# Attention pass: V projection folded into the score slots, on the transpose and output PSUM banks, with QK stores, inverse-sum spreading and next-entry LayerNorm turns rescheduled

A Trainium2 kernel in raw Bass, reviewed for correctness before it was run.

## The reference

~~~python
import numpy as np
import jax
import jax.numpy as jnp
def _softmax(x, axis=-1):
    return jax.nn.softmax(x, axis=axis)
def _gelu(x):
    return jax.nn.gelu(x, approximate=True)
def _silu(x):
    return jax.nn.silu(x)
def _sigmoid(x):
    return jax.nn.sigmoid(x)
def _layernorm(x, axis=-1, eps=1e-05):
    m = jnp.mean(x, axis=axis, keepdims=True)
    v = jnp.var(x, axis=axis, keepdims=True)
    return (x - m) / jnp.sqrt(v + eps)
def _scatter_add(tgt, idx, src, axis=0):
    return tgt.at[idx].add(src)
def _segment_sum(src, seg, n):
    return jax.ops.segment_sum(src, seg, n)
kernel_name = 'mk_seq_preln_d1_jaxref_r2_c3366b'
def setup_inputs(seed: int=0):
    np.random.seed(seed)
    _w = jnp.asarray
    def _L0_attn_setup():
        import jax, jax.numpy as jnp
        import numpy as np
        RSQRT2 = 2 ** (-0.5)
        B, S, D_IN = (2, 2048, 512)
        H, D_HEAD = (8, 64)
        QK_DIM = H * D_HEAD
        V_DIM = H * D_HEAD
        OUT_DIM = D_IN
        LN_EPS = 1e-05
        def _layernorm(y, gamma, beta):
            mu = jnp.mean(y, axis=-1, keepdims=True)
            var = jnp.mean(jnp.square(y - mu), axis=-1, keepdims=True)
            return (y - mu) * jax.lax.rsqrt(var + LN_EPS) * gamma + beta
        key = jax.random.key(seed)
        ks = jax.random.split(key, 8)
        def lecun(k, fan_in, shape):
            return jax.random.normal(k, shape, dtype=jnp.float32) * (1.0 / np.sqrt(fan_in))
        return {'x': jax.random.normal(ks[0], (B, S, D_IN), dtype=jnp.float32), 'W_qk': lecun(ks[1], D_IN, (D_IN, 2 * QK_DIM)), 'b_qk': jnp.zeros((2 * QK_DIM,), jnp.float32), 'W_v': lecun(ks[2], D_IN, (D_IN, V_DIM)), 'b_v': jnp.zeros((V_DIM,), jnp.float32), 'W_out': lecun(ks[3], V_DIM, (V_DIM, OUT_DIM)), 'b_out': jnp.zeros((OUT_DIM,), jnp.float32), 'ln_gamma': jnp.ones((OUT_DIM,), jnp.float32), 'ln_beta': jnp.zeros((OUT_DIM,), jnp.float32)}
    _L0_attn_in = _L0_attn_setup()
    def _L0_ffn_setup():
        import jax, jax.numpy as jnp
        import numpy as np
        DIM = 512
        def _reference_tuple_inner(x, W_r, W_k, W_v, mu_r, mu_k):
            B, T, C = x.shape
            x_prev = jnp.concatenate([jnp.zeros((B, 1, C), x.dtype), x[:, :-1, :]], axis=1)
            xr = mu_r * x + (1.0 - mu_r) * x_prev
            xk = mu_k * x + (1.0 - mu_k) * x_prev
            r = jax.nn.sigmoid(jnp.einsum('btc,dc->btd', xr, W_r))
            k = jnp.einsum('btc,dc->btd', xk, W_k)
            k_act = jnp.square(jax.nn.relu(k))
            out = r * jnp.einsum('btc,dc->btd', k_act, W_v)
            new_state = x[:, -1, :]
            return (out, new_state)
        key = jax.random.key(seed)
        ks = jax.random.split(key, 6)
        B, T, C = (8, 1024, DIM)
        x = jax.random.normal(ks[0], (B, T, C), dtype=jnp.float32)
        s = 1.0 / np.sqrt(C)
        W_r = jax.random.uniform(ks[1], (C, C), jnp.float32, -s, s)
        W_k = jax.random.uniform(ks[2], (C, C), jnp.float32, -s, s)
        W_v = jax.random.uniform(ks[3], (C, C), jnp.float32, -s, s)
        mu_r = jax.random.uniform(ks[4], (C,), jnp.float32)
        mu_k = jax.random.uniform(ks[5], (C,), jnp.float32)
        return {'x': x, 'W_r': W_r, 'W_k': W_k, 'W_v': W_v, 'mu_r': mu_r, 'mu_k': mu_k}
    _L0_ffn_in = _L0_ffn_setup()
    _d = {'L0_attn_x': _L0_attn_in['x'], 'L0_attn_W_qk': _L0_attn_in['W_qk'], 'L0_attn_b_qk': _L0_attn_in['b_qk'], 'L0_attn_W_v': _L0_attn_in['W_v'], 'L0_attn_b_v': _L0_attn_in['b_v'], 'L0_attn_W_out': _L0_attn_in['W_out'], 'L0_attn_b_out': _L0_attn_in['b_out'], 'L0_attn_ln_gamma': _L0_attn_in['ln_gamma'], 'L0_attn_ln_beta': _L0_attn_in['ln_beta'], 'L0_ffn_W_r': _L0_ffn_in['W_r'], 'L0_ffn_W_k': _L0_ffn_in['W_k'], 'L0_ffn_W_v': _L0_ffn_in['W_v'], 'L0_ffn_mu_r': _L0_ffn_in['mu_r'], 'L0_ffn_mu_k': _L0_ffn_in['mu_k']}
    _x0 = _d['L0_attn_x']
    _d['L0_attn_x'] = jax.random.normal(jax.random.fold_in(jax.random.key(seed), 1), (8, 1024, 512), dtype=_x0.dtype)
    del _x0
    return _d
def reference(L0_attn_x, L0_attn_W_qk, L0_attn_b_qk, L0_attn_W_v, L0_attn_b_v, L0_attn_W_out, L0_attn_b_out, L0_attn_ln_gamma, L0_attn_ln_beta, L0_ffn_W_r, L0_ffn_W_k, L0_ffn_W_v, L0_ffn_mu_r, L0_ffn_mu_k):
    def _L0_attn_ref(x, W_qk, b_qk, W_v, b_v, W_out, b_out, ln_gamma, ln_beta):
        import jax, jax.numpy as jnp
        import numpy as np
        RSQRT2 = 2 ** (-0.5)
        B, S, D_IN = (2, 2048, 512)
        H, D_HEAD = (8, 64)
        QK_DIM = H * D_HEAD
        V_DIM = H * D_HEAD
        OUT_DIM = D_IN
        LN_EPS = 1e-05
        def _layernorm(y, gamma, beta):
            mu = jnp.mean(y, axis=-1, keepdims=True)
            var = jnp.mean(jnp.square(y - mu), axis=-1, keepdims=True)
            return (y - mu) * jax.lax.rsqrt(var + LN_EPS) * gamma + beta
        b, s, _ = x.shape
        scale = D_HEAD ** (-0.5)
        qk = x @ W_qk + b_qk
        qk = qk.reshape(b, s, H, D_HEAD, 2)
        q, k = (qk[..., 0], qk[..., 1])
        v = (x @ W_v + b_v).reshape(b, s, H, D_HEAD)
        sim = jnp.einsum('bihd,bjhd->bhij', q, k) * scale
        attn = jax.nn.softmax(sim, axis=-1)
        o = jnp.einsum('bhij,bjhd->bihd', attn, v)
        o = o.reshape(b, s, V_DIM)
        y = _layernorm(o @ W_out + b_out, ln_gamma, ln_beta)
        return (y + x) * RSQRT2
    def _L0_ffn_ref(x, W_r, W_k, W_v, mu_r, mu_k):
        import jax, jax.numpy as jnp
        import numpy as np
        DIM = 512
        def _reference_tuple_inner(x, W_r, W_k, W_v, mu_r, mu_k):
            B, T, C = x.shape
            x_prev = jnp.concatenate([jnp.zeros((B, 1, C), x.dtype), x[:, :-1, :]], axis=1)
            xr = mu_r * x + (1.0 - mu_r) * x_prev
            xk = mu_k * x + (1.0 - mu_k) * x_prev
            r = jax.nn.sigmoid(jnp.einsum('btc,dc->btd', xr, W_r))
            k = jnp.einsum('btc,dc->btd', xk, W_k)
            k_act = jnp.square(jax.nn.relu(k))
            out = r * jnp.einsum('btc,dc->btd', k_act, W_v)
            new_state = x[:, -1, :]
            return (out, new_state)
        return _reference_tuple_inner(x, W_r, W_k, W_v, mu_r, mu_k)[0]
    x = L0_attn_x
    x = x + _L0_attn_ref(_layernorm(x, axis=-1), L0_attn_W_qk, L0_attn_b_qk, L0_attn_W_v, L0_attn_b_v, L0_attn_W_out, L0_attn_b_out, L0_attn_ln_gamma, L0_attn_ln_beta)
    x = x + _L0_ffn_ref(_layernorm(x, axis=-1), L0_ffn_W_r, L0_ffn_W_k, L0_ffn_W_v, L0_ffn_mu_r, L0_ffn_mu_k)
    return x
_drawn_inputs = setup_inputs
def setup_inputs(seed=0):
    import zlib
    import numpy as np
    out = dict(_drawn_inputs(seed))
    spreads = {'L0_attn_b_qk': (0.0, 0.493),
     'L0_attn_b_v': (0.0, 0.1),
     'L0_attn_b_out': (0.0, 0.1),
     'L0_attn_ln_gamma': (1.0, 0.2),
     'L0_attn_ln_beta': (0.0, 0.1)}
    factors = {'L0_ffn_W_r': 5.355, 'L0_ffn_mu_r': 8.0}
    for name, (base, spread) in spreads.items():
        noise = np.random.default_rng([zlib.crc32(name.encode()), seed]).standard_normal(out[name].shape)
        drawn = base * np.exp(spread * noise) if base else spread * noise
        out[name] = jnp.asarray(drawn.astype(out[name].dtype))
    for name, factor in factors.items():
        out[name] = (out[name] * factor).astype(out[name].dtype)
    return out
~~~

## The kernel before

This version passed the check below.

Parts that the change does not touch are left out, as marked.

~~~python
from contextlib import ExitStack
import concourse.bass as bass
from concourse import mybir
F32 = mybir.dt.float32
F32R = mybir.dt.float32r
ALU = mybir.AluOpType
ACT = mybir.ActivationFunctionType
AX_X = mybir.AxisListType.X
P = 128
B, T, C = 8, 1024, 512
HEADS, DH = 8, 64
KC = C // P
TT = T // P
HALF = T // 2
SLOTS = HEADS * TT
LAST_SLOT = SLOTS + 6
XHAT_TURNS = [56, 57, 59, 60, 61, 62, 63, 64]
QUAD = 4
EPS = 1e-5
RSQRT2 = 2.0 ** -0.5
SCALE = DH ** -0.5
def f32(ap):
    return ap.bitcast(F32)
def query_tile(r):
    return r // 2 + (TT // 2) * (r % 2)
def attention_pass(nc, x, w_qk, b_qk, w_v, b_v, o_scratch, ln1_stats, ident):
    with ExitStack() as ctx:
        def sb(name, shape, dt=F32):
            return ctx.enter_context(nc.sbuf_tensor(name, shape, dt))
        def sem(name):
            return ctx.enter_context(nc.semaphore(name))
# ... lines 32 to 53 left out
        bn6 = sb("bn6", [P, TT, 6])
        mean_var = sb("mean_var", [P, TT, 2])
        rstd = sb("rstd", [P, TT])
        neg_half = sb("neg_half", [P, TT])
        eps = sb("eps", [P, TT])
        wqk_raw = probsT[:, 0].rearrange("p a b c -> p (a b c)").rearrange("p (k h d s) -> p k h d s", k=KC, h=HEADS, s=2)
        wv_raw = probsT[:, 1].rearrange("p a b c -> p (a b c)")[:, 0:KC * C].rearrange("p (k n) -> p k n", k=KC)
        ps_scores = [ctx.enter_context(nc.psum_tensor(f"ps_scores{i}", [P, T], F32)) for i in range(2)]
        ps_turnA = ctx.enter_context(nc.psum_tensor("ps_turnA", [P, 4, P], F32))
        ps_turnB = ctx.enter_context(nc.psum_tensor("ps_turnB", [P, 4, P], F32))
        ps_o = ctx.enter_context(nc.psum_tensor("ps_o", [P, HALF], F32))
        ps_misc = ctx.enter_context(nc.psum_tensor("ps_misc", [P, HALF], F32))
        misc4 = ps_misc[:, :].rearrange("p (k n) -> p k n", k=KC)
        w_in = sem("w_in")
        w_split = sem("w_split")
        x_in = [sem(f"x_in{i}") for i in range(4)]
        bn_done = sem("bn_done")
        bn_step = sem("bn_step")
        eps_done = sem("eps_done")
        rstd_done = sem("rstd_done")
        half_set = sem("half_set")
        xhat_done = sem("xhat_done")
        xhatT_done = sem("xhatT_done")
        xT_hi_done = sem("xT_hi_done")
        xT_lo_done = sem("xT_lo_done")
# ... lines 79 to 101 left out
        with nc.Block() as block:
            @block.sync
            def _(sp):
                sp.dma_start(wqk_raw, w_qk.rearrange("(k p) (h d s) -> p k h d s", p=P, h=HEADS, s=2)).then_inc(w_in, 16)
                sp.dma_start(wv_raw, w_v.rearrange("(k p) n -> p k n", p=P)).then_inc(w_in, 16)
                bqk_view = b_qk.rearrange("(h d s) -> s d h", h=HEADS, s=2)
                for s in range(2):
                    sp.dma_start(bqk[s * DH:(s + 1) * DH, :], bqk_view[s], allow_slow_non_contiguous=True).then_inc(w_in, 16)
                sp.dma_start(bv[:, :], b_v.rearrange("(o n) -> o n", o=1).broadcast_to([P, C])).then_inc(w_in, 16)
                def load_x(b, i):
                    sp.dma_start(xb[:, 2 * i:2 * i + 2, :], x_tiles[b][:, 2 * i:2 * i + 2, :]).then_inc(x_in[i], 16)
# ... lines 113 to 116 left out
                def store_o(b, h):
                    sp.wait_ge(o_done, 8 * b + h + 1)
                    for half in range(2):
                        sp.dma_start(o_scratch[b][half, h, :, :],
                                     oT[h % 2][half * DH:(half + 1) * DH, :]).then_inc(oT_free[h % 2], 16)
                for i in range(4):
                    load_x(0, i)
                copy_k(0, 0)
                def entry(b, last):
                    for h in range(HEADS + 1):
                        if h == 0 and not last:
# ... lines 128 to 139 left out
                for i in range(2):
                    sp.wait_ge(oT_free[i], 16 + 128 * B)
            @block.gpsimd
            def _(pool):
# ... lines 144 to 150 left out
                def rstd_of(b):
                    pool.wait_ge(bn_done, b + 1)
                    pool.tensor_tensor(rstd[:, :], mean_var[:, :, 1], eps[:, :], ALU.add).then_inc(eps_done, 1)
                    pool.wait_ge(eps_done, b + 1)
                    pool.tensor_tensor(rstd[:, :], rstd[:, :], neg_half[:, :], ALU.pow).then_inc(rstd_done, 1)
# ... lines 156 to 159 left out
            def _(dve):
                for i in range(2):
                    dve.memset(oT[i][:, :], 0.0).then_inc(oT_free[i], 16)
                dve.wait_ge(w_in, 80)
                steps = 0
                for kc in range(KC):
                    for s, scale in enumerate((SCALE, 1.0)):
                        raw = wqk_raw[:, kc, :, :, s]
                        dve.tensor_scalar(wqk_hi[:, kc, :, s, :], raw, scale, None, ALU.mult).then_inc(w_split, 1)
                        steps += 1
                        dve.wait_ge(w_split, steps)
                        dve.scalar_tensor_tensor(wqk_lo[:, kc, :, s, :], raw, scale, f32(wqk_hi[:, kc, :, s, :]),
                                                 ALU.mult, ALU.subtract).then_inc(w_split, 1)
                        steps += 1
                dve.tensor_copy(wv_hi[:, :, :], wv_raw).then_inc(w_split, 1)
                dve.tensor_scalar(bqk[0:DH, :], bqk[0:DH, :], SCALE, None, ALU.mult).then_inc(w_split, 1)
                dve.wait_ge(w_split, steps + 2)
                dve.tensor_tensor(wv_lo[:, :, :], wv_raw, f32(wv_hi[:, :, :]), ALU.subtract).then_inc(w_split, 1)
                def stats(b, t):
                    dve.wait_ge(x_in[t // 2], 16 * b + 16)
                    dve.bn_stats(bn6[:, t, :], xb[:, t, :]).then_inc(bn_step, 1)
                def aggregate():
                    for t in range(TT):
                        ins = dve.bn_aggr(mean_var[:, t, :], bn6[:, t, :])
                    ins.then_inc(bn_done, 1)
                def keep_stats(b):
                    dve.wait_ge(rstd_done, b + 1)
                    dve.tensor_copy(ln1_stats[:, bass.ds(b * TT, TT), 0], mean_var[:, :, 0])
                    dve.tensor_copy(ln1_stats[:, bass.ds(b * TT, TT), 1], rstd[:, :]).then_inc(stats_kept, 1)
                def normalise(b, t):
                    if t >= 2:
                        dve.wait_ge(xhatT_done, 8 * b + t - 1)
                    dve.tensor_scalar(xhat[t % 2][:, :], xb[:, t, :], mean_var[:, t, 0:1], rstd[:, t:t + 1],
                                      ALU.subtract, ALU.mult).then_inc(xhat_done, 1)
                def store_xT_lo(b, t):
                    dve.wait_ge(xT_hi_done, 8 * b + t + 1)
                    cols = slice(t * P, (t + 1) * P)
                    dve.tensor_tensor(xT_lo[:, :, cols], misc4, f32(xT_hi[:, :, cols]),
                                      ALU.subtract).then_inc(xT_lo_done, 1)
                def store_qk_lo(b, h, half):
                    dve.wait_ge(qk_hi_done, 16 * b + 2 * h + half + 1)
                    cols = slice(half * HALF, (half + 1) * HALF)
                    i = h % 2
                    dve.scalar_tensor_tensor(q_hilo[i][DH:P, cols], ps_misc[0:DH, :], bqk[0:DH, h:h + 1],
                                             f32(q_hilo[i][0:DH, cols]), ALU.add, ALU.subtract)
                    dve.scalar_tensor_tensor(k_lolo[i][DH:P, cols], ps_misc[DH:P, :], bqk[DH:P, h:h + 1],
                                             f32(k_hihi[i][DH:P, cols]), ALU.add, ALU.subtract).then_inc(qk_lo_done, 1)
                for t in range(TT):
                    stats(0, t)
                dve.wait_ge(bn_step, TT)
                aggregate()
                keep_stats(0)
                for t in range(TT):
                    normalise(0, t)
                    if t >= 1:
                        store_xT_lo(0, t - 1)
                store_xT_lo(0, TT - 1)
                for half in range(2):
                    store_qk_lo(0, 0, half)
                def entry(b, last):
                    for t in range(TT):
                        dve.wait_ge(v_done, 8 * b + t + 1)
                        dve.tensor_tensor(v[:, t, :], ps_scores[t // 2 % 2][:, t % 2 * HALF:(t % 2 + 1) * HALF],
                                          bv[:, :], ALU.add).then_inc(v_stored, 1)
                    for n in range(LAST_SLOT + 1):
                        h, r = n // TT, n % TT
                        if r == 6 and h >= 1:
                            dve.wait_ge(pv_done, 8 * b + h)
                            dve.wait_ge(inv_stored, 8 * b + h)
                            dve.wait_ge(oT_free[(h - 1) % 2], 128 * b + 16 + 32 * ((h - 1) // 2))
                            dve.tensor_tensor(oT[(h - 1) % 2][:, :], ps_o[:, :], inv_cols[:, :],
                                              ALU.mult).then_inc(o_done, 1)
                        if n == 6 * TT and not last:
                            dve.wait_ge(bn_step, 8 * b + 16)
                        if n < SLOTS:
                            dve.wait_ge(scores_done, 64 * b + n + 1)
                            dve.tensor_reduce(neg_max[:, h % 2, r:r + 1], ps_scores[n % 2][:, :], AX_X, ALU.max,
                                              negate=True).then_inc(max_done, 1)
                        if 2 <= n < SLOTS + 2:
                            m = n - 2
                            dve.wait_ge(turnB_done, 64 * b + m + 1)
                            dve.tensor_copy(probsT[:, m // QUAD % 2, 4:8, m % 2, m % QUAD // 2 * P:(m % QUAD // 2 + 1) * P],
                                            ps_turnB[:, :, :]).then_inc(turnB_stored, 1)
                        if r == 1 and h >= 1:
                            dve.wait_ge(exp_done, 64 * b + 8 * h)
                            dve.reciprocal(row_inv[:, (h - 1) % 2, :], row_sum[:, (h - 1) % 2, :]).then_inc(recip_done, 1)
                            dve.wait_ge(recip_done, 8 * b + h)
                            dve.tensor_copy(inv_wide[:, (h - 1) % 2, :, :],
                                            row_inv[:, (h - 1) % 2, :].unsqueeze(2).broadcast_to([P, TT, DH])).then_inc(inv_done, 1)
                        if r in (2, 5) and h < HEADS - 1:
                            store_qk_lo(b, h + 1, r // 3)
                        if r in (2, 5) and h == HEADS and not last:
                            store_qk_lo(b + 1, 0, r // 3)
                        if not last:
                            if h == 5:
                                stats(b + 1, r)
                            if h == 6 and r == 0:
                                aggregate()
                            if h == 6 and r == 5:
                                keep_stats(b + 1)
                            if h == 6 and r >= 6:
                                normalise(b + 1, r - 6)
                            if n - 1 in XHAT_TURNS:
                                t = XHAT_TURNS.index(n - 1)
                                store_xT_lo(b + 1, t)
                                if t + 2 < TT:
                                    normalise(b + 1, t + 2)
                with dve.Fori(0, B - 1) as b:
                    entry(b, False)
                entry(B - 1, True)
            @block.scalar
            def _(act):
                def store_xT_hi(b, t):
                    act.wait_ge(xhatT_done, 8 * b + t + 1)
                    act.activation(xT_hi[:, :, t * P:(t + 1) * P], misc4, ACT.Copy).then_inc(xT_hi_done, 1)
                def store_qk_hi(b, h, half):
                    act.wait_ge(qk_done, 16 * b + 2 * h + half + 1)
                    cols = slice(half * HALF, (half + 1) * HALF)
                    i = h % 2
                    act.activation(q_hilo[i][0:DH, cols], ps_misc[0:DH, :], ACT.Identity, bias=bqk[0:DH, h:h + 1])
                    act.activation(k_hihi[i][DH:P, cols], ps_misc[DH:P, :], ACT.Identity,
                                   bias=bqk[DH:P, h:h + 1]).then_inc(qk_hi_done, 1)
                for t in range(TT):
                    store_xT_hi(0, t)
                for half in range(2):
                    store_qk_hi(0, 0, half)
                def entry(b, last):
                    for n in range(LAST_SLOT + 1):
                        h, r = n // TT, n % TT
                        if 1 <= n <= SLOTS:
                            m = n - 1
                            act.wait_ge(max_done, 64 * b + m + 1)
                            if m >= 3:
                                act.wait_ge(turnB_done, 64 * b + m - 2)
                            act.activation(probs[m % 3][:, :], ps_scores[m % 2][:, :], ACT.Exp,
                                           bias=neg_max[:, m // TT % 2, m % TT:m % TT + 1],
                                           accum_out=row_sum[:, m // TT % 2, m % TT:m % TT + 1]).then_inc(exp_done, 1)
                        if r == 3 and h >= 1:
                            act.wait_ge(inv_turned, 8 * b + h)
                            if h >= 2:
                                act.wait_ge(o_done, 8 * b + h - 1)
                            act.activation(inv_cols[:, :], ps_misc[:, :], ACT.Copy).then_inc(inv_stored, 1)
                        if 2 <= n < SLOTS + 2:
                            m = n - 2
                            act.wait_ge(turnA_done, 64 * b + m + 1)
                            act.activation(probsT[:, m // QUAD % 2, 0:4, m % 2, m % QUAD // 2 * P:(m % QUAD // 2 + 1) * P],
                                           ps_turnA[:, :, :], ACT.Copy).then_inc(turnA_stored, 1)
                        if r in (2, 5) and h < HEADS - 1:
                            store_qk_hi(b, h + 1, r // 3)
                        if r in (2, 5) and h == HEADS and not last:
                            store_qk_hi(b + 1, 0, r // 3)
                        if not last and n - 1 in XHAT_TURNS:
                            store_xT_hi(b + 1, XHAT_TURNS.index(n - 1))
                with act.Fori(0, B - 1) as b:
                    entry(b, False)
                entry(B - 1, True)
            @block.tensor
            def _(pe):
                def turn_xhat(b, t):
                    pe.wait_ge(xhat_done, 8 * b + t + 1)
                    for k in range(KC):
                        ins = pe.transpose(misc4[:, k, :], xhat[t % 2][:, k * P:(k + 1) * P], ident[:, :])
                    ins.then_inc(xhatT_done, 1)
                def project_qk(b, h, half, parts):
                    cols = slice(half * HALF, (half + 1) * HALF)
                    prods = [(w, xt, kc) for kc in range(KC) for w, xt in ((wqk_lo, xT_hi), (wqk_hi, xT_lo), (wqk_hi, xT_hi))]
                    for part in parts:
                        for n in range(6 * part, 6 * part + 6):
                            w, xt, kc = prods[n]
                            ins = pe.matmul(ps_misc[:, :], w[:, kc, h, :, :].rearrange("p s d -> p (s d)"), xt[:, kc, cols],
                                            start=(n == 0), stop=(n == 11))
                    if 1 in parts:
                        ins.then_inc(qk_done, 1)
                def misc_free_of_qk(b, h, half):
                    pe.wait_ge(qk_hi_done, 16 * b + 2 * h + half + 1)
                    pe.wait_ge(qk_lo_done, 16 * b + 2 * h + half + 1)
                def misc_free_of_xhat(b, t):
                    pe.wait_ge(xT_hi_done, 8 * b + t + 1)
                    pe.wait_ge(xT_lo_done, 8 * b + t + 1)
                pe.wait_ge(ident_set, 2)
                for t in range(TT):
                    if t >= 1:
                        misc_free_of_xhat(0, t - 1)
                    turn_xhat(0, t)
                misc_free_of_xhat(0, TT - 1)
                pe.wait_ge(w_split, 4 * KC + 3)
                project_qk(0, 0, 0, (0, 1))
                misc_free_of_qk(0, 0, 0)
                project_qk(0, 0, 1, (0, 1))
                def scores(b, n):
                    h, r = n // TT, n % TT
                    if r == 0:
                        pe.wait_ge(qk_lo_done, 16 * b + 2 * h + 2)
                        pe.wait_ge(k_copied[h % 2], 128 * b + 32 * (h // 2) + 32)
                    if n >= 2:
                        pe.wait_ge(exp_done, 64 * b + n - 1)
                    tile = slice(query_tile(r) * P, (query_tile(r) + 1) * P)
                    for half in range(2):
                        cols = slice(half * HALF, (half + 1) * HALF)
                        for i, k in enumerate((k_lolo, k_hihi)):
                            ins = pe.matmul(ps_scores[n % 2][:, cols], q_hilo[h % 2][:, tile], k[h % 2][:, cols],
                                            start=(i == 0), stop=(i == 1))
                    ins.then_inc(scores_done, 1)
                def turn_probs(b, m):
                    pe.wait_ge(exp_done, 64 * b + m + 1)
                    for ps, first, stored, done in ((ps_turnA, 0, turnA_stored, turnA_done),
# ... lines 366 to 368 left out
                        for j in range(4):
                            ins = pe.transpose(ps[:, j, :], probs[m % 3][:, (first + j) * P:(first + j + 1) * P], ident[:, :])
                        ins.then_inc(done, 1)
                def p_at_v(b, quad, part):
                    h, q2 = quad // 2, quad % 2
                    if part == 0:
                        pe.wait_ge(turnA_stored, 64 * b + QUAD * quad + QUAD)
                        pe.wait_ge(turnB_stored, 64 * b + QUAD * quad + QUAD)
                        if q2 == 0 and h >= 1:
                            pe.wait_ge(o_done, 8 * b + h)
                    for jt in (2 * part, 2 * part + 1):
                        for half in range(2):
                            ins = pe.matmul(ps_o[half * DH:(half + 1) * DH, q2 * 2 * P:(q2 + 1) * 2 * P],
                                            v[:, jt, h * DH:(h + 1) * DH], probsT[:, quad % 2, jt, half, :],
                                            start=(jt == 0), stop=(jt == TT - 1))
                    if part == 3 and q2 == 1:
                        ins.then_inc(pv_done, 1)
                def spread_inv(b, h):
                    pe.wait_ge(inv_done, 8 * b + h + 1)
                    for m in range(4):
                        cols = inv_wide[:, h % 2, 2 * m:2 * m + 2, :].rearrange("p r d -> p (r d)")
                        ins = pe.transpose(ps_misc[:, m * P:(m + 1) * P], cols, ident[:, :])
                    ins.then_inc(inv_turned, 1)
                def entry(b, last):
                    for t in range(TT):
                        if t >= 4:
                            pe.wait_ge(v_stored, 8 * b + t - 3)
                        out = ps_scores[t // 2 % 2][:, t % 2 * HALF:(t % 2 + 1) * HALF]
                        prods = [(xt, w, kc) for kc in range(KC) for xt, w in ((xT_lo, wv_hi), (xT_hi, wv_lo), (xT_hi, wv_hi))]
                        for i, (xt, w, kc) in enumerate(prods):
                            ins = pe.matmul(out, xt[:, kc, t * P:(t + 1) * P], w[:, kc, :], start=(i == 0), stop=(i == 11))
                        ins.then_inc(v_done, 1)
                    pe.wait_ge(v_stored, 8 * b + TT)
                    for n in range(LAST_SLOT):
                        h, r = n // TT, n % TT
                        if n < SLOTS:
                            scores(b, n)
                        if 2 <= n < SLOTS + 2:
                            turn_probs(b, n - 2)
                        if n >= 6:
                            p_at_v(b, (n - 6) // QUAD, (n - 6) % QUAD)
                        if r == 2 and h >= 1:
                            if h == HEADS - 1 and not last:
                                misc_free_of_xhat(b + 1, 1)
                            elif h < HEADS - 1:
                                misc_free_of_qk(b, h + 1, 0)
                            elif not last:
                                misc_free_of_qk(b + 1, 0, 0)
                            spread_inv(b, h - 1)
                        if h < HEADS - 1:
                            if r == 0:
                                misc_free_of_qk(b, h, 1)
                                project_qk(b, h + 1, 0, (0,))
                            if r == 1:
                                project_qk(b, h + 1, 0, (1,))
                            if r == 3:
                                misc_free_of_qk(b, h + 1, 0)
                                if h >= 1:
                                    pe.wait_ge(inv_stored, 8 * b + h)
                                project_qk(b, h + 1, 1, (0,))
                            if r == 4:
                                project_qk(b, h + 1, 1, (1,))
                        if not last and n in XHAT_TURNS:
                            t = XHAT_TURNS.index(n)
                            if t == 0:
                                misc_free_of_qk(b, h, 1)
                            else:
                                misc_free_of_xhat(b + 1, t - 1)
                            if t == 2:
                                pe.wait_ge(inv_stored, 8 * b + h)
                            turn_xhat(b + 1, t)
                        if h == HEADS and not last:
                            if r == 1:
                                misc_free_of_xhat(b + 1, TT - 1)
                                project_qk(b + 1, 0, 0, (0, 1))
                            if r == 3:
                                pe.wait_ge(inv_stored, 8 * b + h)
                                project_qk(b + 1, 0, 1, (0,))
                            if r == 4:
                                project_qk(b + 1, 0, 1, (1,))
                with pe.Fori(0, B - 1) as b:
                    entry(b, False)
                entry(B - 1, True)
def mix_pass(nc, x, o_scratch, w_out, b_out, gamma, beta, w_r, w_k, w_v, mu_r, mu_k, out, ln1_stats, ident):
    with ExitStack() as ctx:
        def sb(name, shape, dt=F32):
            return ctx.enter_context(nc.sbuf_tensor(name, shape, dt))
        def sem(name):
            return ctx.enter_context(nc.semaphore(name))
        CHUNK = T // 2
        NT = CHUNK // P
        CHUNKS = B * 2
        NAMES = ("out", "r", "k", "v")
# ... lines 462 to 492 left out
        bank = [ctx.enter_context(nc.psum_tensor(f"bank{i}", [P, C], F32)) for i in range(8)]
# ... lines 494 to 550 left out
        with nc.Block() as block:
            @block.sync
            def _(sp):
# ... lines 554 to 564 left out
                load(0)
                def step(g, par, first, second):
                    if first and not (isinstance(g, int) and g == CHUNKS - 1):
                        sp.wait_ge(o_lo_done, g + 1)
# ... lines 569 to 577 left out
            def _(pool):
# ... lines 579 to 581 left out
                pool.wait_ge(small_set, 2)
                def step(g, par, first, second):
                    if first:
                        pool.wait_ge(bn_y, g + 1)
                        pool.tensor_tensor(rstd_y[:, :], mv_y[:, :, 1], eps[:, :], ALU.add).then_inc(eps_step, 1)
                        pool.wait_ge(eps_step, 2 * g + 3)
                        pool.tensor_tensor(rstd_y[:, :], rstd_y[:, :], neg_half[:, :], ALU.pow).then_inc(rstd_y_done, 1)
                        for t in range(NT):
                            pool.wait_ge(res_act, 4 * g + t + 1)
                            pool.tensor_tensor(xc[:, t, :], xc[:, t, :], bet[:, :], ALU.add).then_inc(res_done, 1)
                        pool.wait_ge(bn_2, g + 1)
                        pool.tensor_tensor(rstd_2[:, :], mv_2[:, :, 1], eps[:, :], ALU.add).then_inc(eps_step, 1)
                        pool.wait_ge(eps_step, 2 * g + 4)
                        pool.tensor_tensor(rstd_2[:, :], rstd_2[:, :], neg_half[:, :], ALU.pow).then_inc(rstd_2_done, 1)
                    if second:
                        for t in range(NT):
                            pool.wait_ge(rkv_done, 4 * g - 3 + t)
                            pool.tensor_tensor(gate[:, t, :], gate[:, t, :], x2[1 - par][:, t, :],
                                               ALU.add).then_inc(sum_done, 1)
                over_steps(pool, step)
            @block.vector
            def _(dve):
                dve.wait_ge(w_in[4], 80)
                dve.tensor_scalar(gam[:, :], gam[:, :], RSQRT2, None, ALU.mult).then_inc(small_set, 1)
                dve.tensor_scalar(bet[:, :], bet[:, :], RSQRT2, None, ALU.mult).then_inc(small_set, 1)
                for n in "kr":
                    dve.tensor_scalar(mu1[n][:, :], mu[n][:, :], -1.0, 1.0, ALU.mult, ALU.add).then_inc(small_set, 1)
                dve.memset(lnT[:, :, 0:1], 0.0).then_inc(small_set, 1)
                dve.wait_ge(w_in[0], 16)
# ... lines 611 to 620 left out
                def residual_scales(g):
                    dve.tensor_scalar(xs[:, :, 0], ln1_stats[:, bass.ds(g * NT, NT), 1], RSQRT2, None,
                                      ALU.mult).then_inc(xs_step, 1)
                    dve.tensor_copy(st1[:, :, 0], ln1_stats[:, bass.ds(g * NT, NT), 0]).then_inc(xs_step, 1)
                    dve.wait_ge(xs_step, 3 * g + 2)
                    dve.scalar_tensor_tensor(xs[:, :, 1], st1[:, :, 0], -1.0, xs[:, :, 0], ALU.mult,
                                             ALU.mult).then_inc(xs_step, 1)
                    dve.wait_ge(xs_step, 3 * g + 3)
                    dve.tensor_scalar(xs[:, :, 0], xs[:, :, 0], 1.0, None, ALU.add).then_inc(xs_done, 1)
                def split_o(g):
                    dve.wait_ge(o_hi_done, g + 1)
                    dve.tensor_tensor(o_lo[:, :, :], o_raw[:, :, :], f32(o_hi[:, :, :]), ALU.subtract).then_inc(o_lo_done, 1)
                def store_y(g, t):
                    dve.wait_ge(y_done, 4 * g + t + 1)
                    dve.tensor_tensor(y[:, t, :], ps_y[t % 2][:, :], bo[:, :], ALU.add).then_inc(y_stored, 1)
                    dve.wait_ge(y_stored, 4 * g + t + 1)
                    dve.bn_stats(bn6[:, t, :], y[:, t, :]).then_inc(bn_step, 1)
                def aggregate(mv, done):
                    for t in range(NT):
                        ins = dve.bn_aggr(mv[:, t, :], bn6[:, t, :])
                    ins.then_inc(done, 1)
                def residual(g, par, t):
                    dve.scalar_tensor_tensor(y[:, t, :], y[:, t, :], mv_y[:, t, 0:1], gam[:, :], ALU.subtract,
                                             ALU.mult).then_inc(t1_done, 1)
                    dve.wait_ge(res_done, 4 * g + t + 1)
                    dve.wait_ge(t1_done, 4 * g + t + 1)
                    dve.scalar_tensor_tensor(x2[par][:, t, :], y[:, t, :], rstd_y[:, t:t + 1], xc[:, t, :], ALU.mult,
                                             ALU.add).then_inc(x2_done, 1)
                    dve.wait_ge(x2_done, 4 * g + t + 1)
                    dve.bn_stats(bn6[:, t, :], x2[par][:, t, :]).then_inc(bn2_step, 1)
                def activation_lo(f, d):
                    dve.wait_ge(act_hi_done, 4 * f + d + 1)
                    dve.tensor_tensor(relu[:, d % 2, :], relu[:, d % 2, :], relu[:, d % 2, :], ALU.mult).then_inc(sq_done, 1)
                    dve.wait_ge(sq_done, 4 * f + d + 1)
                    dve.tensor_tensor(act_lo[:, d, :], relu[:, d % 2, :], f32(act_hi[:, d, :]),
                                      ALU.subtract).then_inc(act_lo_done, 1)
                def gated(f, t):
                    dve.wait_ge(kv_done, 4 * f + t + 1)
                    dve.wait_ge(gate_done, 4 * f + t + 1)
                    dve.tensor_tensor(gate[:, t, :], ps_v[t % 2][:, :], gate[:, t, :], ALU.mult).then_inc(rkv_done, 1)
                def mix(g, n):
                    for kc in range(KC):
                        dve.wait_ge(before_done[n], 4 * g + kc + 1)
                        dve.scalar_tensor_tensor(mixed[:, kc, :], lnT[:, kc, 1:CHUNK + 1], mu[n][:, kc:kc + 1],
                                                 mixed[:, kc, :], ALU.mult, ALU.add).then_inc(mixed_done[n], 1)
                    for kc in range(KC):
                        dve.wait_ge(m_hi_done[n], 4 * g + kc + 1)
# ... lines 668 to 670 left out
                split_o(0)
                def step(g, par, first, second):
                    f = g - 1
                    if first:
# ... lines 675 to 697 left out
                    if first:
# ... lines 699 to 703 left out
                        for t in range(NT):
                            dve.tensor_scalar(y[:, t, :], x2[par][:, t, :], mv_2[:, t, 0:1], rstd_2[:, t:t + 1],
                                              ALU.subtract, ALU.mult).then_inc(ln2_done, 1)
                    if second:
                        for t in range(NT):
# ... lines 709 to 714 left out
            def _(act):
                for i, n in enumerate(("r", "k", "v")):
                    for kc in range(KC):
                        u = KC * i + kc
                        act.wait_ge(w_turned, u + 1)
                        act.activation(hi[n][:, kc, :], bank[u % 8][:, :], ACT.Copy).then_inc(w_hi_done, 1)
                def split_o(g):
                    act.wait_ge(o_in, 16 * g + 16)
                    act.activation(o_hi[:, :, :], o_raw[:, :, :], ACT.Copy).then_inc(o_hi_done, 1)
                def mix_before(g, n, kc):
                    act.activation(mixed[:, kc, :], lnT[:, kc, 0:CHUNK], ACT.Copy,
                                   scale=mu1[n][:, kc:kc + 1]).then_inc(before_done[n], 1)
                def mix_hi(g, n, kc):
                    act.wait_ge(mixed_done[n], 4 * g + kc + 1)
                    act.activation(m_hi[n][:, kc, :], mixed[:, kc, :], ACT.Copy).then_inc(m_hi_done[n], 1)
                act.wait_ge(wo_split, 2)
                split_o(0)
                def step(g, par, first, second):
                    f = g - 1
                    if first:
# ... lines 735 to 754 left out
                    if first:
                        for t in range(NT):
# ... lines 757 to 759 left out
                            act.activation(lnT[:, :, 1 + t * P:1 + (t + 1) * P],
                                           ps_y[t % 2][:, :].rearrange("p (k n) -> p k n", k=KC),
                                           ACT.Copy).then_inc(lnT_done, 1)
                        act.wait_ge(lnT_done, 4 * g + 4)
                        for kc in range(KC):
# ... lines 765 to 774 left out
            def _(pe):
                for i, n in enumerate(("r", "k", "v")):
                    pe.wait_ge(w_in[i + 1], 16)
                    for kc in range(KC):
# ... lines 779 to 781 left out
                        for d in range(KC):
                            ins = pe.transpose(bank[u % 8][:, d * P:(d + 1) * P], raw[n][:, d, kc * P:(kc + 1) * P],
                                               ident[:, :])
                        ins.then_inc(w_turned, 1)
                pe.wait_ge(w_lo_done, 3 * KC)
                def product(out, a_hi, a_lo, b_hi, b_lo, a_cols, b_cols, done):
# ... lines 788 to 832 left out
def seq_preln_block(nc, x, w_qk, b_qk, w_v, b_v, w_out, b_out, gamma, beta, w_r, w_k, w_v2, mu_r, mu_k, out):
    with ExitStack() as ctx:
        ident = ctx.enter_context(nc.sbuf_tensor("ident", [P, P], F32))
        ln1_stats = ctx.enter_context(nc.sbuf_tensor("ln1_stats", [P, B * TT, 2], F32))
        o_scratch = nc.dram_tensor("o_scratch", [B, 2, HEADS, DH, HALF], F32, kind="Internal").ap()
        attention_pass(nc, x, w_qk, b_qk, w_v, b_v, o_scratch, ln1_stats, ident)
        mix_pass(nc, x, o_scratch, w_out, b_out, gamma, beta, w_r, w_k, w_v2, mu_r, mu_k, out, ln1_stats, ident)
_INS = ["L0_attn_x", "L0_attn_W_qk", "L0_attn_b_qk", "L0_attn_W_v", "L0_attn_b_v", "L0_attn_W_out", "L0_attn_b_out",
        "L0_attn_ln_gamma", "L0_attn_ln_beta", "L0_ffn_W_r", "L0_ffn_W_k", "L0_ffn_W_v", "L0_ffn_mu_r", "L0_ffn_mu_k"]
def kernel(**inputs):
# ... lines 843 to 848 left out
    for name in _INS:
        a = _np.ascontiguousarray(inputs[name])
        arrays[f"in_{name}_dram"] = a
        args.append(nc.dram_tensor(f"in_{name}_dram", a.shape, _mybir.dt.from_np(a.dtype), kind="ExternalInput").ap())
    args.append(nc.dram_tensor("out_dram", [B, T, C], F32, kind="ExternalOutput").ap())
# ... lines 854 to 857 left out
~~~

## The change

The V projection no longer runs as a block before the score slots. Its eight tiles are spread over slots 0 to 5, using `ps_turnA`, `ps_turnB` and `ps_o` while those banks are idle, so the score banks can start at once. The QK projection is cut into smaller pieces, its stores move to slots 3 and 6 of each head, and the spreading of the inverse row sums and the next entry's transposes move to match. On DVE and ACT, the QK stores and the stores of the next entry's transposes, which free `ps_misc`, are placed ahead of the probability copies.

~~~diff
--- before.py
+++ after.py
@@ -13,9 +13,12 @@
 TT = T // P
 HALF = T // 2
 SLOTS = HEADS * TT
 LAST_SLOT = SLOTS + 6
-XHAT_TURNS = [56, 57, 59, 60, 61, 62, 63, 64]
+XHAT_TURNS = [56, 57, 58, 59, 61, 62, 63, 64]
+V_SLOTS = [0, 0, 1, 1, 2, 3, 4, 5]
+QK_STORES = [3, 6]
+NEXT_QK_STORES = [66, 70]
 QUAD = 4
 EPS = 1e-5
 RSQRT2 = 2.0 ** -0.5
 SCALE = DH ** -0.5
@@ -62,8 +65,10 @@
         ps_turnA = ctx.enter_context(nc.psum_tensor("ps_turnA", [P, 4, P], F32))
         ps_turnB = ctx.enter_context(nc.psum_tensor("ps_turnB", [P, 4, P], F32))
         ps_o = ctx.enter_context(nc.psum_tensor("ps_o", [P, HALF], F32))
         ps_misc = ctx.enter_context(nc.psum_tensor("ps_misc", [P, HALF], F32))
+        v_banks = [ps_turnA[:, :, :].rearrange("p a b -> p (a b)"), ps_turnB[:, :, :].rearrange("p a b -> p (a b)")] * 2
+        v_banks = v_banks[0:3] + [ps_o[:, :]] * 5
         misc4 = ps_misc[:, :].rearrange("p (k n) -> p k n", k=KC)
         w_in = sem("w_in")
         w_split = sem("w_split")
         x_in = [sem(f"x_in{i}") for i in range(4)]
@@ -216,41 +221,30 @@
                 store_xT_lo(0, TT - 1)
                 for half in range(2):
                     store_qk_lo(0, 0, half)
                 def entry(b, last):
-                    for t in range(TT):
-                        dve.wait_ge(v_done, 8 * b + t + 1)
-                        dve.tensor_tensor(v[:, t, :], ps_scores[t // 2 % 2][:, t % 2 * HALF:(t % 2 + 1) * HALF],
-                                          bv[:, :], ALU.add).then_inc(v_stored, 1)
                     for n in range(LAST_SLOT + 1):
                         h, r = n // TT, n % TT
-                        if r == 6 and h >= 1:
-                            dve.wait_ge(pv_done, 8 * b + h)
-                            dve.wait_ge(inv_stored, 8 * b + h)
-                            dve.wait_ge(oT_free[(h - 1) % 2], 128 * b + 16 + 32 * ((h - 1) // 2))
-                            dve.tensor_tensor(oT[(h - 1) % 2][:, :], ps_o[:, :], inv_cols[:, :],
-                                              ALU.mult).then_inc(o_done, 1)
                         if n == 6 * TT and not last:
                             dve.wait_ge(bn_step, 8 * b + 16)
                         if n < SLOTS:
                             dve.wait_ge(scores_done, 64 * b + n + 1)
                             dve.tensor_reduce(neg_max[:, h % 2, r:r + 1], ps_scores[n % 2][:, :], AX_X, ALU.max,
                                               negate=True).then_inc(max_done, 1)
-                        if 2 <= n < SLOTS + 2:
-                            m = n - 2
-                            dve.wait_ge(turnB_done, 64 * b + m + 1)
-                            dve.tensor_copy(probsT[:, m // QUAD % 2, 4:8, m % 2, m % QUAD // 2 * P:(m % QUAD // 2 + 1) * P],
-                                            ps_turnB[:, :, :]).then_inc(turnB_stored, 1)
+                        for t in range(TT):
+                            if V_SLOTS[t] == n:
+                                dve.wait_ge(v_done, 8 * b + t + 1)
+                                dve.tensor_tensor(v[:, t, :], v_banks[t], bv[:, :], ALU.add).then_inc(v_stored, 1)
                         if r == 1 and h >= 1:
                             dve.wait_ge(exp_done, 64 * b + 8 * h)
                             dve.reciprocal(row_inv[:, (h - 1) % 2, :], row_sum[:, (h - 1) % 2, :]).then_inc(recip_done, 1)
                             dve.wait_ge(recip_done, 8 * b + h)
                             dve.tensor_copy(inv_wide[:, (h - 1) % 2, :, :],
                                             row_inv[:, (h - 1) % 2, :].unsqueeze(2).broadcast_to([P, TT, DH])).then_inc(inv_done, 1)
-                        if r in (2, 5) and h < HEADS - 1:
-                            store_qk_lo(b, h + 1, r // 3)
-                        if r in (2, 5) and h == HEADS and not last:
-                            store_qk_lo(b + 1, 0, r // 3)
+                        if r in QK_STORES and h < HEADS - 1:
+                            store_qk_lo(b, h + 1, QK_STORES.index(r))
+                        if n in NEXT_QK_STORES and not last:
+                            store_qk_lo(b + 1, 0, NEXT_QK_STORES.index(n))
                         if not last:
                             if h == 5:
                                 stats(b + 1, r)
                             if h == 6 and r == 0:
@@ -263,8 +257,19 @@
                                 t = XHAT_TURNS.index(n - 1)
                                 store_xT_lo(b + 1, t)
                                 if t + 2 < TT:
                                     normalise(b + 1, t + 2)
+                        if 2 <= n < SLOTS + 2:
+                            m = n - 2
+                            dve.wait_ge(turnB_done, 64 * b + m + 1)
+                            dve.tensor_copy(probsT[:, m // QUAD % 2, 4:8, m % 2, m % QUAD // 2 * P:(m % QUAD // 2 + 1) * P],
+                                            ps_turnB[:, :, :]).then_inc(turnB_stored, 1)
+                        if r == 5 and h >= 1:
+                            dve.wait_ge(pv_done, 8 * b + h)
+                            dve.wait_ge(inv_stored, 8 * b + h)
+                            dve.wait_ge(oT_free[(h - 1) % 2], 128 * b + 16 + 32 * ((h - 1) // 2))
+                            dve.tensor_tensor(oT[(h - 1) % 2][:, :], ps_o[:, :], inv_cols[:, :],
+                                              ALU.mult).then_inc(o_done, 1)
                 with dve.Fori(0, B - 1) as b:
                     entry(b, False)
                 entry(B - 1, True)
             @block.scalar
@@ -278,8 +283,13 @@
                     i = h % 2
                     act.activation(q_hilo[i][0:DH, cols], ps_misc[0:DH, :], ACT.Identity, bias=bqk[0:DH, h:h + 1])
                     act.activation(k_hihi[i][DH:P, cols], ps_misc[DH:P, :], ACT.Identity,
                                    bias=bqk[DH:P, h:h + 1]).then_inc(qk_hi_done, 1)
+                def store_inv(b, h):
+                    act.wait_ge(inv_turned, 8 * b + h)
+                    if h >= 2:
+                        act.wait_ge(o_done, 8 * b + h - 1)
+                    act.activation(inv_cols[:, :], ps_misc[:, :], ACT.Copy).then_inc(inv_stored, 1)
                 for t in range(TT):
                     store_xT_hi(0, t)
                 for half in range(2):
                     store_qk_hi(0, 0, half)
@@ -293,24 +303,23 @@
                                 act.wait_ge(turnB_done, 64 * b + m - 2)
                             act.activation(probs[m % 3][:, :], ps_scores[m % 2][:, :], ACT.Exp,
                                            bias=neg_max[:, m // TT % 2, m % TT:m % TT + 1],
                                            accum_out=row_sum[:, m // TT % 2, m % TT:m % TT + 1]).then_inc(exp_done, 1)
-                        if r == 3 and h >= 1:
-                            act.wait_ge(inv_turned, 8 * b + h)
-                            if h >= 2:
-                                act.wait_ge(o_done, 8 * b + h - 1)
-                            act.activation(inv_cols[:, :], ps_misc[:, :], ACT.Copy).then_inc(inv_stored, 1)
+                        if n == 61:
+                            store_inv(b, 7)
+                        if r in QK_STORES and h < HEADS - 1:
+                            store_qk_hi(b, h + 1, QK_STORES.index(r))
+                        if n in NEXT_QK_STORES and not last:
+                            store_qk_hi(b + 1, 0, NEXT_QK_STORES.index(n))
+                        if not last and n - 1 in XHAT_TURNS:
+                            store_xT_hi(b + 1, XHAT_TURNS.index(n - 1))
                         if 2 <= n < SLOTS + 2:
                             m = n - 2
                             act.wait_ge(turnA_done, 64 * b + m + 1)
                             act.activation(probsT[:, m // QUAD % 2, 0:4, m % 2, m % QUAD // 2 * P:(m % QUAD // 2 + 1) * P],
                                            ps_turnA[:, :, :], ACT.Copy).then_inc(turnA_stored, 1)
-                        if r in (2, 5) and h < HEADS - 1:
-                            store_qk_hi(b, h + 1, r // 3)
-                        if r in (2, 5) and h == HEADS and not last:
-                            store_qk_hi(b + 1, 0, r // 3)
-                        if not last and n - 1 in XHAT_TURNS:
-                            store_xT_hi(b + 1, XHAT_TURNS.index(n - 1))
+                        if r == 4 and h >= 1 and n != 60:
+                            store_inv(b, h)
                 with act.Fori(0, B - 1) as b:
                     entry(b, False)
                 entry(B - 1, True)
             @block.tensor
@@ -319,17 +328,16 @@
                     pe.wait_ge(xhat_done, 8 * b + t + 1)
                     for k in range(KC):
                         ins = pe.transpose(misc4[:, k, :], xhat[t % 2][:, k * P:(k + 1) * P], ident[:, :])
                     ins.then_inc(xhatT_done, 1)
-                def project_qk(b, h, half, parts):
+                def project_qk(b, h, half, first, end):
                     cols = slice(half * HALF, (half + 1) * HALF)
                     prods = [(w, xt, kc) for kc in range(KC) for w, xt in ((wqk_lo, xT_hi), (wqk_hi, xT_lo), (wqk_hi, xT_hi))]
-                    for part in parts:
-                        for n in range(6 * part, 6 * part + 6):
-                            w, xt, kc = prods[n]
-                            ins = pe.matmul(ps_misc[:, :], w[:, kc, h, :, :].rearrange("p s d -> p (s d)"), xt[:, kc, cols],
-                                            start=(n == 0), stop=(n == 11))
-                    if 1 in parts:
+                    for n in range(first, end):
+                        w, xt, kc = prods[n]
+                        ins = pe.matmul(ps_misc[:, :], w[:, kc, h, :, :].rearrange("p s d -> p (s d)"), xt[:, kc, cols],
+                                        start=(n == 0), stop=(n == 11))
+                    if end == 12:
                         ins.then_inc(qk_done, 1)
                 def misc_free_of_qk(b, h, half):
                     pe.wait_ge(qk_hi_done, 16 * b + 2 * h + half + 1)
                     pe.wait_ge(qk_lo_done, 16 * b + 2 * h + half + 1)
@@ -342,11 +350,16 @@
                         misc_free_of_xhat(0, t - 1)
                     turn_xhat(0, t)
                 misc_free_of_xhat(0, TT - 1)
                 pe.wait_ge(w_split, 4 * KC + 3)
-                project_qk(0, 0, 0, (0, 1))
+                project_qk(0, 0, 0, 0, 12)
                 misc_free_of_qk(0, 0, 0)
-                project_qk(0, 0, 1, (0, 1))
+                project_qk(0, 0, 1, 0, 12)
+                def project_v(b, t):
+                    prods = [(xt, w, kc) for kc in range(KC) for xt, w in ((xT_lo, wv_hi), (xT_hi, wv_lo), (xT_hi, wv_hi))]
+                    for i, (xt, w, kc) in enumerate(prods):
+                        ins = pe.matmul(v_banks[t], xt[:, kc, t * P:(t + 1) * P], w[:, kc, :], start=(i == 0), stop=(i == 11))
+                    ins.then_inc(v_done, 1)
                 def scores(b, n):
                     h, r = n // TT, n % TT
                     if r == 0:
                         pe.wait_ge(qk_lo_done, 16 * b + 2 * h + 2)
@@ -389,64 +402,71 @@
                         cols = inv_wide[:, h % 2, 2 * m:2 * m + 2, :].rearrange("p r d -> p (r d)")
                         ins = pe.transpose(ps_misc[:, m * P:(m + 1) * P], cols, ident[:, :])
                     ins.then_inc(inv_turned, 1)
                 def entry(b, last):
-                    for t in range(TT):
-                        if t >= 4:
-                            pe.wait_ge(v_stored, 8 * b + t - 3)
-                        out = ps_scores[t // 2 % 2][:, t % 2 * HALF:(t % 2 + 1) * HALF]
-                        prods = [(xt, w, kc) for kc in range(KC) for xt, w in ((xT_lo, wv_hi), (xT_hi, wv_lo), (xT_hi, wv_hi))]
-                        for i, (xt, w, kc) in enumerate(prods):
-                            ins = pe.matmul(out, xt[:, kc, t * P:(t + 1) * P], w[:, kc, :], start=(i == 0), stop=(i == 11))
-                        ins.then_inc(v_done, 1)
-                    pe.wait_ge(v_stored, 8 * b + TT)
                     for n in range(LAST_SLOT):
                         h, r = n // TT, n % TT
                         if n < SLOTS:
                             scores(b, n)
+                        for t in range(TT):
+                            if V_SLOTS[t] == n:
+                                if t in (2, 4, 5, 6, 7):
+                                    pe.wait_ge(v_stored, 8 * b + (1 if t == 2 else t))
+                                project_v(b, t)
+                        if r == 4 and 1 <= h < HEADS - 1:
+                            misc_free_of_qk(b, h + 1, 0)
+                            spread_inv(b, h - 1)
+                        if n == SLOTS + 4:
+                            if not last:
+                                misc_free_of_qk(b + 1, 0, 0)
+                            spread_inv(b, HEADS - 1)
+                        if n == 2:
+                            pe.wait_ge(v_stored, 8 * b + 3)
                         if 2 <= n < SLOTS + 2:
                             turn_probs(b, n - 2)
+                        if n == 6:
+                            pe.wait_ge(v_stored, 8 * b + TT)
                         if n >= 6:
                             p_at_v(b, (n - 6) // QUAD, (n - 6) % QUAD)
-                        if r == 2 and h >= 1:
-                            if h == HEADS - 1 and not last:
-                                misc_free_of_xhat(b + 1, 1)
-                            elif h < HEADS - 1:
-                                misc_free_of_qk(b, h + 1, 0)
-                            elif not last:
-                                misc_free_of_qk(b + 1, 0, 0)
-                            spread_inv(b, h - 1)
                         if h < HEADS - 1:
                             if r == 0:
                                 misc_free_of_qk(b, h, 1)
-                                project_qk(b, h + 1, 0, (0,))
+                                project_qk(b, h + 1, 0, 0, 4)
                             if r == 1:
-                                project_qk(b, h + 1, 0, (1,))
-                            if r == 3:
+                                project_qk(b, h + 1, 0, 4, 8)
+                            if r == 2:
+                                project_qk(b, h + 1, 0, 8, 12)
+                            if r == 4:
                                 misc_free_of_qk(b, h + 1, 0)
                                 if h >= 1:
                                     pe.wait_ge(inv_stored, 8 * b + h)
-                                project_qk(b, h + 1, 1, (0,))
-                            if r == 4:
-                                project_qk(b, h + 1, 1, (1,))
+                                project_qk(b, h + 1, 1, 0, 6)
+                            if r == 5:
+                                project_qk(b, h + 1, 1, 6, 12)
+                        if n == 60:
+                            if last:
+                                misc_free_of_qk(b, h, 1)
+                            else:
+                                misc_free_of_xhat(b + 1, 3)
+                            spread_inv(b, h - 1)
                         if not last and n in XHAT_TURNS:
                             t = XHAT_TURNS.index(n)
                             if t == 0:
                                 misc_free_of_qk(b, h, 1)
                             else:
                                 misc_free_of_xhat(b + 1, t - 1)
-                            if t == 2:
+                            if t == 4:
                                 pe.wait_ge(inv_stored, 8 * b + h)
                             turn_xhat(b + 1, t)
-                        if h == HEADS and not last:
-                            if r == 1:
+                        if not last:
+                            if n == 65:
                                 misc_free_of_xhat(b + 1, TT - 1)
-                                project_qk(b + 1, 0, 0, (0, 1))
-                            if r == 3:
+                                project_qk(b + 1, 0, 0, 0, 12)
+                            if n == 68:
                                 pe.wait_ge(inv_stored, 8 * b + h)
-                                project_qk(b + 1, 0, 1, (0,))
-                            if r == 4:
-                                project_qk(b + 1, 0, 1, (1,))
+                                project_qk(b + 1, 0, 1, 0, 6)
+                            if n == 69:
+                                project_qk(b + 1, 0, 1, 6, 12)
                 with pe.Fori(0, B - 1) as b:
                     entry(b, False)
                 entry(B - 1, True)
 def mix_pass(nc, x, o_scratch, w_out, b_out, gamma, beta, w_r, w_k, w_v, mu_r, mu_k, out, ln1_stats, ident):
~~~

## The check

The check is the build for the chip, then a run in the instruction-level simulator with its race detector on. The run must end, and the outputs must be finite and agree with the reference within bounds. The ways it can end:

A. it passes
B. a data race: two accesses to the same memory (SBUF, PSUM or DRAM) that nothing orders, a PSUM bank conflict among them
C. a semaphore race: a wait that different increments can meet, or an increment or clear that is not ordered with a wait and can change what the wait sees
D. deadlock or hang: instructions wait on each other for ever, whether the build finds the cycle, the simulator stops, or the run times out
E. NaN or inf turns up in an output or on the way
F. wrong values: finite, but they differ from the reference by more than the check allows
G. a read of memory that was never written or still holds another tile's data, or an access out of bounds
H. the build refuses the kernel: no space, an operand or instruction that the hardware rules do not allow, or a check of the builder such as low-precision accumulation
I. the chip stops the program with an error

## The review, before the run

**V banks.** PE writes, DVE reads.
- Tiles 0 and 1 go to `ps_turnA` and `ps_turnB` in slot 0. The last readers of those banks are the copies of m=63. PE has already waited for `turnA_stored` and `turnB_stored` at 64b+64 in `p_at_v` quad 15, slot 66 of the previous entry.
- Tile 2 reuses `ps_turnA` after `v_stored` 8b+1, so tile 0 has been read.
- Tile 3 is the first write to `ps_o` and has no wait of its own. The last reader is the previous entry's `oT` multiply, DVE slot 69. PE passed the 8b+1 wait for tile 2 just before, and DVE makes that increment later in its program than the multiply. The old code relied on the same kind of order for quad 0.
- Tiles 4 to 7 wait for 8b+t, which means tile t-1 has left `ps_o`.
- `turn_probs(0)` waits for 8b+3 (tiles 0 to 2). Slot 6 waits for 8b+8 before `p_at_v` takes `ps_o` and reads `v`.

**Score banks.** `scores(b, 0)` and `scores(b, 1)` have no wait on the banks. PE's `turn_probs(63)` waited for `exp_done` 64b+64 in the previous entry, and each exp waited for its max. Safe.

**ps_misc, heads 0 to 6.**
- Half 0 is accumulated at r=0, 1, 2 with nothing else writing the bank.
- It is stored at r=3. PE waits in `misc_free_of_qk(b, h + 1, 0)` before `spread_inv` at r=4.
- Half 1 starts after `inv_stored` 8b+h. ACT reaches `store_inv` after the copy of m=8h+2, and PE issues that transpose between the spread and the wait, so there is no cycle.
- Half 1 ends at r=5 and is stored at r=6. The next r=0 waits for it.

**ps_misc, slots 56 to 70, not last.**
- Turns 0 to 3 run in slots 56 to 59, and their stores in 57 to 60.
- Slot 60 waits for `misc_free_of_xhat(b + 1, 3)` and then spreads head 6. ACT stores it in slot 61. Turn 4 in slot 61 waits for `inv_stored` 8b+7 (`if t == 4`).
- Turns 5 to 7 run in 62 to 64. Turn 7 is stored in 65, where PE waits and projects half 0. That half is stored in 66.
- Slot 68 waits for that store, spreads head 7, waits for 8b+8 and starts half 1. Half 1 ends in 69 and is stored in 70.
- `normalise` for t=2 to 7 lands in slots 57, 58, 59, 60, 62 and 63. Each wait on `xhatT_done` is for a turn in an earlier PE slot.

**ps_misc, last entry.** Slot 68 spreads with no direct wait. PE passed `o_done` 8b+7 in slot 62, and DVE gave that only after `inv_stored` 8b+7. Ordered.

**Counts per entry.**
- `inv_turned`: six at r=4, then slots 60 and 68, so 8.
- `inv_stored`: seven at r=4 (n=60 excluded) plus slot 61, so 8, in head order.
- `o_done`: slots 13 to 69, 8. `v_done` and `v_stored`: 8.
- `qk_done`: one per call with `end == 12`, 16. `qk_hi_done` and `qk_lo_done`: 14 plus slots 66 and 70, 16.

**Output multiply at r=5.** `pv_done` for head h-1 comes in PE slot 8h+5. DVE waits for it at the end of that slot, after the `turnB` copy. PE needs `o_done` only in slot 8h+6. No cycle.

**Other buffers.**
- `xT_hi` and `xT_lo` are overwritten from slot 57; their last readers in the entry are in slot 53.
- `inv_wide` is read by slot 8h+4 and rewritten two heads later, behind exps that waited on later PE work.
- `inv_cols` keeps its `o_done` wait.
- `v` is overwritten only after a `v_done` that follows all old `p_at_v` reads.

**Hardware rules.** Each V product fills one 2 KiB bank and opens with `start=(i == 0)`. The Trainium skill page "PSUM — Partial Sum Buffer" says the first matmul's flag clears the written bits of the whole bank over its quadrants, so leftovers from other uses cannot be added. Products and their order within a sum are unchanged, so the numerics are too.

**Least trust.** Tile 3 into `ps_o`, which leans on tile 2's wait, and the omitted SP lines, whose order of `copy_k` and `store_o` must tolerate the multiply now coming before the second QK store. Their order in those lines makes neither DVE nor PE wait on a later SP step.

Chances: A 88%, B 4%, C 1%, D 4%, E 0.5%, F 1%, G 0.5%, H 1%, I 0%.

Forecast: A

## The result

The version passed the check.

## Which parts matter

Each of these was run through the same check:

- the change without its part at lines 220 to 252 (from `for t in range(TT):`) of the kernel before: deadlocked ("DeadlockException: Deadlock detected! / simulate(): machine quiescent with 18 timeline(s) still parked — deadlock: /   core 0 I-1828: parked on DeviceAcquire { device: Engine { engine: Activation, component: WAIT_STAGE }, role: OTHER, parts: DeviceParts { mask: 65535, mode: 0 } }")

## Why

The version passed. One run with a part left out shows that the DVE part at lines 220 to 252, taken as a whole, is needed by the rest, and the rest of this account is read from the code.

**V tiles on DVE and PE.** In the new code, DVE's slot 0 takes the max of `scores(b, 0)` first and then stores tiles 0 and 1. PE's slots 0 and 1 issue tiles 0 to 3, and slot 2 begins with `scores(b, 2)`, which waits for `exp_done` 64b+1 before tile 4. That exp needs `max_done` 64b+1, which DVE's slot 0 gives before it asks for any V tile.

The run without the DVE part at lines 220 to 252 keeps the old block of eight `dve.wait_ge(v_done, 8 * b + t + 1)` ahead of slot 0, and it deadlocked. The same part holds the old QK store slots and the early `ps_turnB` copy and multiply, which that run also kept; in DVE's code they stand after the block.
- In DVE's code order, the wait for the fifth tile stands before the first `tensor_reduce`.
- In PE's code order, `scores(b, 2)` stands before the fifth tile.
- DVE therefore waits for PE's tile 4, PE waits for ACT's first exp, and ACT waits for DVE's first max.

The message shows an Activation wait stage parked, which fits. It names no semaphore, so the cycle is deduced from the code.

**`ps_turnA` and `ps_turnB`.** Tile 2 reuses `ps_turnA` after `v_stored` 8b+1. Before `turn_probs(b, 0)` PE runs `pe.wait_ge(v_stored, 8 * b + 3)`, which covers tiles 0 to 2. Earlier in the same slot tile 4 has already waited for `v_stored` 8b+4, so this line repeats a wait that PE has passed. Without both waits the transposes could overwrite tile 2 or tile 1 before DVE had read it. Not run.

**`ps_o`.** Tiles 4 to 7 each wait for the previous tile through `v_stored` 8b+t. Slot 6 waits for 8b+8 before the first `p_at_v`. Tile 3 has no wait of its own. PE has passed `v_stored` 8b+1, which DVE increments after the previous entry's last multiply by program order.

**`ps_scores`.** V no longer uses these banks. In the next entry, slots 0 and 1 are covered because `turn_probs` of m=63 waited for `exp_done` 64b+64.

**`ps_misc`.**
- In the heads where `r == 4` spreads, PE spreads, then issues `turn_probs`, and only then waits for `inv_stored`. ACT's slot 4 copies the turned probabilities before `store_inv`, so the wait must stay behind the transposes. Placed ahead of them it would form a cycle. Not run.
- In the slots of head 7, when the entry is not the last, the spread of head 6's sums sits in slot 60, behind `misc_free_of_xhat(b + 1, 3)`. ACT stores it in slot 61, and turn 4 waits for it through `if t == 4`.
- `store_inv` runs at slots 12, 20, 28, 36, 44, 52, 61 and 68, eight per entry. Dropping `n != 60` would add a ninth increment. Not run.

**Output multiply.** It now ends slot 8h+5. `pv_done` comes from the same PE slot, and PE needs `o_done` only in slot 8h+6.

**What is not settled.** No other part was left out alone, so the new slot numbers, the store positions and the moved multiply are shown to work together, not shown to be needed. The order of `copy_k` and `store_o` on the sync engine is in lines left out above. Speed is not shown.

## On a chip

The pass was in the simulator, so nothing shown tells how the overlapping engines behave on silicon. The Trainium skill page "PSUM — Partial Sum Buffer" says that two engines meeting in one bank and quadrant raise a collision error. Tile 3's write to `ps_o` is kept apart from the previous entry's multiply, in the printed waits, by DVE program order ahead of later instructions' increments (`qk_lo_done` in slot 70 and `v_stored` 8b+1), which is read from the code.

## The review in hindsight

The forecast of A was right. The step that decided it was the walk through the reused banks with absolute counts: `v_stored` 8b+3 ahead of the first transposes (which tile 4's wait for 8b+4 in the same slot already covers, a point the review does not make), 8b+8 ahead of the first `p_at_v`, and the `ps_misc` chain through slots 56 to 70. The eight increments per entry for `inv_turned` and `inv_stored` also check out, `inv_stored` with slot 60 excluded and slot 61 added.

There is one real gap. The V section shows that each wait protects data, but never writes out the cycle test for the start of an entry. That test runs through `scores(b, 2)`, `exp_done`, `max_done` and DVE's slot 0. It is the chain that deadlocks when DVE keeps its old V block, and the new code is free of that cycle because DVE's slot 0 gives the first max before DVE waits for the fifth tile in slot 2. The review's written cycle tests are at the `inv_stored` waits, the `xhatT_done` waits and the output multiply.

The closing claim that the order of `copy_k` and `store_o` makes neither DVE nor PE wait on a later SP step rests on lines not printed. The pass agrees with it but does not prove it.

## What to carry to other kernels

When a block of work on one engine is spread over the steps of a pipeline, the consumer's waits must be checked against the new order, and here they had to be spread to match. The run that kept the consumer's eight waits in front of the first step deadlocked. For each wait on the moved work, follow the producer's code backwards through every wait it must pass first, not the nearest alone (tile 4's nearest is `v_stored` 8b+4, which would miss `exp_done` 64b+1), and on through the other engines. A chain that comes back to work standing after that wait in its own engine's code is a cycle. Do this as a separate pass from checking that a reused bank has been read.
